# A change to a kernel

A Trainium2 kernel in raw Bass. Each change is traced through the code before it is run; then its result is given, and at the end why.

## The kernel

This version passes the check below. Parts that the changes do not touch are left out, as marked.

~~~python
import numpy as np
import concourse.bass as bass
from concourse import mybir
from contextlib import ExitStack
FP32 = mybir.dt.float32
BF16 = mybir.dt.bfloat16
INT32 = mybir.dt.int32
ALU = mybir.AluOpType
ACT = mybir.ActivationFunctionType
AX = mybir.AxisListType
P = 128
D = 128
TOK = 256
TILES = TOK // P
HEADS = 16
HD = D // HEADS
PAIRS = HEADS // 2
# ... lines 18 to 27 left out
VW = 32
class Slots:
    def __init__(self, first):
        self.shifts1 = 1
        self.shifts0 = 11 if first else 9
        self.v = 14 if first else 4
        self.xt = 0 if first else 12
# ... lines 35 to 42 stand in the diff
    def __init__(self, half, odd):
        self.half, self.odd = half, odd
    def plus(self, k):
        n = self.odd + k
        return Batch(self.half + n // 2 if n // 2 else self.half, n % 2)
    def number(self):
        return self.half * 2 + self.odd if self.odd else self.half * 2
def wait(eng, sem, count):
    if isinstance(count, int) and count <= 0:
        return
    eng.wait_ge(sem, count)
# ... lines 54 to 58 left out
def steps(eng, n, ahead, behind, step):
    def peeled(i):
        step(Batch(i // 2, i % 2), lambda k: 0 <= i + k < n)
    start = max(2, behind + behind % 2)
    end = start + (n - ahead - start) // 2 * 2
    for i in range(-ahead, start):
        peeled(i)
    with eng.Fori(start // 2, end // 2) as half:
        step(Batch(half, 0), lambda k: True)
        step(Batch(half, 1), lambda k: True)
    for i in range(end, n + behind):
        peeled(i)
def times(i, k, n):
    if isinstance(i.half, int):
        return max(0, min(n, 2 * i.half + i.odd + k + 1))
    assert i.odd + k + 1 > -2, "a loop's first step is 2 or later, and no wait is for less than one"
    return i.half * 2 + (i.odd + k + 1)
# ... lines 76 to 83 left out
class Core:
    def __init__(self, nc, ctx, n):
        self.nc, self.ctx, self.n = nc, ctx, n
        sb = self.sb
        self.bank = [ctx.enter_context(nc.psum_tensor(f"bank{k}", [P, BANK], FP32)) for k in range(8)]
        self.x_all = sb("x_all", [P, n, TILES, D])
        self.x_all_loads = 4
        self.x_all_loaded = self.sem("x_all_loaded")
        self.xh_all = sb("xh_all", [P, n, TILES, D])
        self.ident = sb("ident", [P, P])
# ... lines 94 to 97 left out
        self.b0_out = sb("b0_out", [P, D])
# ... lines 99 to 105 left out
        self.mix = sb("mix", [P, HEADS, D])
# ... lines 107 to 111 left out
        self.ln_shift = sb("ln_shift", [P, 2, TILES])
        self.minus_half = sb("minus_half", [P, 2, TILES])
        self.k_stack = [sb(f"k_stack{k}", [P, PAIRS, TOK], BF16) for k in range(2)]
        self.q_stack = [sb(f"q_stack{k}", [P, 2, PAIRS, TOK], BF16) for k in range(2)]
    def sb(self, name, shape, dt=FP32):
        return self.ctx.enter_context(self.nc.sbuf_tensor(name, shape, dt))
    def sem(self, name):
        return self.ctx.enter_context(self.nc.semaphore(name))
def prepare(nc, core, w):
    bank = core.bank
    with ExitStack() as ctx:
        def sb(name, shape, dt=FP32):
            return ctx.enter_context(nc.sbuf_tensor(name, shape, dt))
        def sem(name):
            return core.sem(name)
# ... lines 127 to 129 left out
        raw_mix = sb("raw_mix", [1, HEADS * HEADS])
# ... lines 131 to 134 left out
        scaled = sb("scaled", [P, 3, 3, D])
# ... lines 136 to 154 left out
        scaled_ready = sem("scaled_ready")
# ... lines 156 to 159 left out
        with nc.Block() as block:
            @block.sync
            def _(sp):
# ... lines 163 to 170 left out
                to = core.x_all[:, :, :, :].rearrange("p b t d -> p (b t) d")
# ... lines 172 to 192 left out
            def _(dve):
# ... lines 194 to 207 left out
                dve.tensor_copy(core.ident_bf[:, :], core.ident[:, :])
                dve.wait_ge(load_ffn0, 32)
                for k, raw in enumerate((raw_fc, raw_proj)):
                    dve.tensor_reduce(totals[:, k:k + 1], raw[:, :, :], op=ALU.add, axis=AX.XY,
                                      apply_absolute_value=True).then_inc(sums_ready, 1)
                dve.wait_ge(gamma_total, 1)
                dve.tensor_scalar(gamma[:, :], bank[7][:, 0:2], 1.0 / (4 * P * D), 1e-6,
                                  ALU.mult, ALU.add).then_inc(gamma_step, 1)
                dve.wait_ge(gamma_step, 1)
                dve.tensor_scalar(bounds[:, 0, :], gamma[:, :], 0.5, None, ALU.mult).then_inc(gamma_step, 1)
                dve.tensor_scalar(bounds[:, 1, :], gamma[:, :], -0.5, None, ALU.mult).then_inc(gamma_step, 1)
# ... lines 219 to 229 left out
                dve.tensor_scalar(scaled[:, :, :, :].rearrange("p a c d -> p (a c d)"),
                                  raw_int[:, :, :, :].rearrange("p a c d -> p (a c d)"), float(np.float32(1.0 / 127.0)), None,
                                  ALU.mult).then_inc(scaled_ready, 1)
# ... lines 233 to 244 left out
                dve.tensor_copy(core.b0_out[:, :], bank[1][:, 384:512])
                mixed = bank[1][:, 128:384].rearrange("p (g h) -> p h g", h=HEADS)
                for d in range(HD):
                    dve.tensor_copy(core.mix[:, :, :].rearrange("p h (g d) -> p h g d", d=HD)[:, :, :, d], mixed)
# ... lines 249 to 255 left out
                for k, to in enumerate((core.w1_gate, core.w1_up, core.w1_down)):
                    dve.tensor_copy(to[:, :, :].rearrange("p c d -> p (c d)"), bank[4 + k][:, 0:3 * D])
            @block.tensor
            def _(pe):
                pe.wait_ge(ident_step, 2)
                pe.wait_ge(load_attn, 32)
                for t in range(3):
                    pe.transpose(bank[0][:, t * D:(t + 1) * D], raw_qkv[:, t, :], core.ident[:, :])
                pe.transpose(bank[0][:, 3 * D:4 * D], raw_out[:, :], core.ident[:, :]).then_inc(attn_turned, 1)
                pe.wait_ge(consts_ready, 1)
                pe.wait_ge(load_rest, 16 * 9)
                pe.transpose(bank[1][:, 0:10], raw_rows[:, :], core.ident[0:10, 0:10])
# ... lines 268 to 271 left out
                for k in range(2):
                    pe.wait_ge(ternary_ready, k + 1)
                    for c in range(4):
                        last = pe.transpose(bank[2 + k][:, c * D:(c + 1) * D], ternary[:, k, c, :], core.ident[:, :])
                    last.then_inc(ffn0_turned, 1)
                pe.wait_ge(scaled_ready, 1)
                for k in range(3):
                    for c in range(3):
                        last = pe.transpose(bank[4 + k][:, c * D:(c + 1) * D], scaled[:, k, c, :], core.ident[:, :])
                last.then_inc(ffn1_turned, 1)
def attention(nc, core, layer, x_dram, scratch):
    n = core.n
    first = layer == 0
    sides = 2 if first else 1
    scale = float(1.0 / np.sqrt(np.float32(HD))) if first else 1.0
    half_heads = HEADS // 2
    s1 = core.bank[0:2]
    s2 = core.bank[2:4]
    pv = core.bank[4:6]
    m0, m1 = core.bank[6], core.bank[7]
    groups = HEADS // 4
    slots = Slots(first)
    with ExitStack() as ctx:
        def sb(name, shape, dt=FP32):
            return ctx.enter_context(nc.sbuf_tensor(f"{name}_{layer}", shape, dt))
        def sem(name):
            return core.sem(f"{name}_{layer}")
# ... lines 299 to 304 left out
        shifts = sb("shifts", [P, TILES, 2, half_heads], BF16)
        shift_rows = [sb(f"shift_rows{k}", [half_heads, TOK], BF16) for k in range(2)]
        probs = sb("probs", [P, RING, TILES, TOK])
        added = sb("added", [P, TILES, D]) if first else None
        y = sb("y", [P, TILES, D])
        stats = sb("stats", [P, TILES, 6])
        moments = sb("moments", [P, TILES, 2])
        shifted_var = sb("shifted_var", [P, TILES])
        rstd = sb("rstd", [P, TILES])
        o_t = sb("o_t", [P, TOK])
        if first:
            values = [sb(f"values{k}", [P, TILES, HEADS, VW]) for k in range(2)]
            heads_t = [sb(f"heads_t{k}", [P, groups, TOK]) for k in range(2)]
            recips = sb("recips", [P, 2, TILES, half_heads])
            o = sb("o", [P, TILES, D])
            x_v = sb("x_v", [P, TOK])
        else:
# ... lines 322 to 328 stand in the diff
        xt_ready = sem("xt_ready")
        x_v_ready = sem("x_v_ready")
        qk_in_psum = sem("qk_in_psum")
        qk_taken = sem("qk_taken")
# ... lines 333 to 336 left out
        var_ready = sem("var_ready")
# ... lines 338 to 342 left out
        values_ready = sem("values_ready")
        max_in_psum = sem("max_in_psum")
        max_done = sem("max_done")
        shifts_in_psum = sem("shifts_in_psum")
        shift_rows_ready = sem("shift_rows_ready")
        shifted = [sem(f"shifted{k}") for k in range(2)]
        s_in_psum = sem("s_in_psum")
# ... lines 350 to 355 stand in the diff
        ot_in_psum = sem("ot_in_psum")
        ot_ready = sem("ot_ready")
        out_in_psum = sem("out_in_psum")
        added_ready = sem("added_ready")
        y_ready = sem("y_ready")
        stats_ready = sem("stats_ready")
        moments_ready = sem("moments_ready")
        rstd_ready = sem("rstd_ready")
        x_ready = sem("x_ready")
        def stack_rows(parity):
            return slice(parity * HEAD_ROWS, (parity + 1) * HEAD_ROWS)
        with nc.Block() as block:
            @block.sync
            def _(sp):
                source = x_dram.rearrange("b (t p) d -> b p t d", p=P) if first else None
                def shift_rows_in(b, hf):
                    wait_apart(sp, shift_rows_ready, b.number() * 2 + (hf + 1))
# ... lines 373 to 375 left out
                def stack_in(b, i, on, hf):
                    if on(0):
                        wait_apart(sp, s_in_psum, i.number() * HEADS + half_heads * (hf + 1))
                    prs = slice(4 * hf, 4 * hf + 4)
                    for parity in range(2):
                        for side, to in ((0, core.k_stack[b.odd][stack_rows(parity), prs, :]),
                                         (1, core.q_stack[b.odd][stack_rows(parity), parity, prs, :])):
                            src = scratch[side, :, parity * 64:(parity + 1) * 64, :].rearrange(
                                "s (d r) n -> s d r n", r=PAIRS)[:, :, prs, :].rearrange("s d r n -> s d (r n)")
                            sp.dma_start(to.rearrange("q r n -> q (r n)"), src).then_inc(stacked[hf], 16)
                def step(i, on):
                    if on(4):
                        b = i.plus(4)
                        wait_apart(sp, xt_in_psum, times(i, 2, n))
                        src = source[b.number(), :, :, :] if first else core.xh_all[:, b.number(), :, :]
                        sp.dma_start(x_in[b.odd][:, :, :], src).then_inc(x_loaded[b.odd], 16)
                    if on(0):
                        shift_rows_in(i, 1)
                    if on(2):
                        b = i.plus(2)
                        wait_apart(sp, parts_ready, times(i, 2, n))
                        wait_apart(sp, stacked[0], times(i, 1, n) * 64)
                        wait_apart(sp, stacked[1], times(i, 1, n) * 64)
                        for s, m in RUNS:
                            k = K_PART[s]
                            src = parts[:, k:k + 1, sides - 1, :]
                            if m > 1:
                                src = src.broadcast_to([P, m, TOK])
                            sp.dma_start(scratch[0, s:s + m, :, :].rearrange("s r n -> r s n"), src).then_inc(parts_written, 16)
                            sp.dma_start(scratch[1, s:s + m, :, :].rearrange("s r n -> r s n"),
                                         parts[:, Q_PART[s]:Q_PART[s] + m, 0, :]).then_inc(parts_written, 16)
                        wait_apart(sp, parts_written, times(i, 2, n) * (32 * len(RUNS)))
                        stack_in(b, i, on, 0)
                    if on(1):
                        shift_rows_in(i.plus(1), 0)
                    if on(2):
                        stack_in(i.plus(2), i, on, 1)
# ... lines 413 to 443 stand in the diff
                    if first:
                        pool.tensor_tensor(exact[:, :, :], turned[:, :, 0, :], turned[:, :, 1, :], op=ALU.add).then_inc(exact_ready, 1)
                        pool.wait_ge(exact_ready, times(b, 0, n))
                    wait(pool, parts_written, times(b, -1, n) * (32 * len(RUNS)))
                    pool.tensor_tensor(parts[:, 0, :, :], exact[:, :, :], zeros, op=ALU.add).then_inc(part0_ready, 1)
                    pool.wait_ge(part0_ready, times(b, 0, n))
                    pool.tensor_tensor(rest[:, :, :], exact[:, :, :], parts[:, 0, :, :], op=ALU.subtract).then_inc(rest_ready, 1)
                    pool.wait_ge(rest_ready, times(b, 0, n))
# ... lines 452 to 458 stand in the diff
                    act.wait_ge(shifts_in_psum, b.number() * 2 + (hf + 1))
                    wait(act, shifted[hf], b.number() * 32)
                    act.activation(shift_rows[hf][:, :], m0[:, :].bitcast(BF16)[0:half_heads, 0:TOK], ACT.Copy).then_inc(shift_rows_ready, 1)
# ... lines 462 to 467 stand in the diff
                            shift_rows_out(i, 1)
                        if s == 3 and first and on(-1):
                            take_heads(i.plus(-1), 3)
                        if s == slots.v and on(1):
                            b = i.plus(1)
                            act.wait_ge(v_in_psum, times(i, 1, n))
                            if first:
                                wait(act, pv_done, times(i, -1, n) * groups)
                                act.activation(values[b.odd][:, :, :, 0:HD],
# ... lines 477 to 483 stand in the diff
                        if s == slots.ot and on(-1):
                            act.wait_ge(ot_in_psum, times(i, -1, n))
                            act.activation(o_t[:, :], m1[:, 0:TOK], ACT.Copy).then_inc(ot_ready, 1)
                        if s == slots.shifts0 and on(1):
                            shift_rows_out(i.plus(1), 0)
                        if s == slots.xt and first and on(1):
                            act.activation(x_v[:, :], x_t[i.plus(1).odd][:, :], ACT.Copy).then_inc(x_v_ready, 1)
                        if s == slots.xt and on(3):
                            b = i.plus(3)
                            act.wait_ge(xt_in_psum, times(i, 3, n))
                            if first:
                                wait(act, x_v_ready, times(i, 1, n))
                                act.activation(x_t[b.odd][:, :], m1[:, 0:TOK], ACT.Copy).then_inc(xt_ready, 1)
                            else:
                                act.activation(x_t[b.odd][:, :], m1[:, 0:TOK], ACT.Identity, scale=core.cols[:, 8:9],
                                               bias=core.cols[:, 9:10]).then_inc(xt_ready, 1)
                        if on(0):
                            act.wait_ge(s_in_psum, i.number() * HEADS + (s + 1))
                            if first and s % 4 == 0:
                                wait(act, pv_done, i.number() * groups + (s // 4 - 1))
                            if not first:
# ... lines 505 to 524 stand in the diff
                    dve.wait_ge(heads_in_psum, times(i, -2, n) * 2 + (2 - k))
                    dve.reciprocal(recips[:, k, :, :], heads_of(k)[:, :, :, HD]).then_inc(recips_ready, 1)
                def scale_heads(i, k):
                    dve.wait_ge(recips_ready, times(i, -2, n) * 2 + (2 - k))
                    dve.tensor_tensor(o[:, :, k * 64:(k + 1) * 64].rearrange("p t (h d) -> p t h d", d=HD),
                                      heads_of(k)[:, :, :, 0:HD],
                                      recips[:, k, :, :].unsqueeze(3).broadcast_to([P, TILES, half_heads, HD]),
# ... lines 532 to 545 stand in the diff
                            b = i.plus(1)
                            hf, col = s // half_heads, s % 2 * 4 + s // 2 % 4
# ... lines 548 to 555 stand in the diff
                            side = int(s == slots.k)
                            dve.wait_ge(qk_in_psum, times(i, 2, n) * 2 + (side + 1))
                            wait(dve, exact_ready, times(i, 2, n))
                            dve.tensor_tensor(turned[:, side, :, :], (m1, m0)[side][:, :].rearrange("p (v n) -> p v n", v=2),
                                              core.rope[:, :, :], op=ALU.mult).then_inc(qk_taken, 1)
                        if not first and s == slots.q and on(3):
                            dve.wait_ge(qk_in_psum, times(i, 3, n))
                            wait(dve, rest_ready, times(i, 2, n))
                            dve.tensor_copy(exact[:, 0, :], m1[:, 0:TOK]).then_inc(qk_taken, 1)
                        if s == slots.out and on(-1):
                            b = i.plus(-1)
                            wait(dve, x_ready, times(i, -2, n) * TILES)
                            if first:
                                dve.wait_ge(added_ready, times(i, -1, n))
                            dve.wait_ge(out_in_psum, times(i, -1, n))
                            dve.tensor_tensor(y[:, :, :], m1[:, 0:TOK].rearrange("p (t d) -> p t d", t=TILES),
                                              added[:, :, :] if first else core.x_all[:, b.number(), :, :],
                                              op=ALU.add).then_inc(y_ready, 1)
                        if s == slots.out + 1 and on(-1):
                            wait_apart(dve, y_ready, times(i, -1, n))
                            for t in range(TILES):
                                dve.bn_stats(stats[:, t, :], y[:, t, :]).then_inc(stats_ready, 1)
                        if s == slots.out + 2 and on(-1):
                            wait_apart(dve, var_ready, times(i, -2, n))
                            wait_apart(dve, stats_ready, times(i, -1, n) * TILES)
                            for t in range(TILES):
                                dve.bn_aggr(moments[:, t, :], stats[:, t, :]).then_inc(moments_ready, 1)
                        if s == slots.norm and on(-slots.norm_lag):
                            b = i.plus(-slots.norm_lag)
                            dve.wait_ge(rstd_ready, times(b, 0, n))
                            dve.wait_ge(moments_ready, times(b, 0, n) * TILES)
                            for t in range(TILES):
                                dve.tensor_scalar(core.x_all[:, b.number(), t, :], y[:, t, :], moments[:, t, 0:1],
                                                  rstd[:, t:t + 1], ALU.subtract, ALU.mult).then_inc(x_ready, 1)
                for v in values:
# ... lines 591 to 594 left out
                if first:
                    for k, v in enumerate(values):
                        dve.wait_ge(ones_ready, k + 1)
                        dve.memset(v[:, :, :, HD:HD + 1], 1.0).then_inc(ones_ready, 1)
                steps(dve, n, 3, slots.norm_lag, step)
            @block.tensor
            def _(pe):
                def shifts_turned(b, hf):
                    pe.wait_ge(max_done, b.number() * HEADS + half_heads * (hf + 1))
                    for t in range(TILES):
                        last = pe.transpose(m0[:, :].bitcast(BF16)[0:half_heads, t * P:(t + 1) * P], shifts[:, t, hf, :],
                                            core.ident_bf[:, :])
                    last.then_inc(shifts_in_psum, 1)
                def products_by_group(b, g, t):
                    if t == 0:
                        if g == 0:
                            pe.wait_ge(v_taken, b.number() + 1)
                        pe.wait_ge(exp_done, b.number() * HEADS + 4 * (g + 1))
                        wait(pe, pv_taken, b.number() * groups + (g - 1))
                    for a in range(4):
                        h = 4 * g + a
                        last = pe.matmul(pv[g % 2][VW * a:VW * (a + 1), 0:TOK], values[b.odd][:, t, h, :],
                                         probs[:, h % RING, t, :], start=(t == 0), stop=(t == TILES - 1),
                                         skip_group_check=True)
                    if t == TILES - 1:
# ... lines 620 to 628 stand in the diff
                                             values[b.odd][:, t, h, :], start=(t == 0), stop=(t == TILES - 1))
                    last.then_inc(pv_done, 1)
                def step(i, on):
                    for s in range(HEADS):
                        if s == slots.shifts1 and on(0):
                            pe.wait_ge(shift_rows_ready, i.number() * 2 + 1)
# ... lines 635 to 637 left out
                        if s == slots.v and on(1):
                            b = i.plus(1)
                            if first:
                                pe.wait_ge(x_v_ready, times(i, 1, n))
                                wait(pe, shift_rows_ready, b.number() * 2 + 1)
# ... lines 643 to 646 left out
                            for t in range(TILES):
                                last = pe.matmul(m0[:, t * P:(t + 1) * P], x_turned[:, t * P:(t + 1) * P], w_v,
                                                 start=True, stop=True)
                            last.then_inc(v_in_psum, 1)
                        if s in slots.heads and on(-1):
                            b = i.plus(-1)
                            k = slots.heads.index(s)
                            pe.wait_ge(pv_taken, times(i, -1, n) * groups)
# ... lines 655 to 657 left out
                            else:
                                wait(pe, qk_taken, times(i, 3, n) * 2 - 1)
                                wait(pe, y_ready, times(i, -2, n))
                            for t in range(TILES):
                                for g in range(2):
                                    last = pe.transpose((m0, m1)[k][:, (2 * t + g) * P:(2 * t + g + 1) * P],
                                                        heads_t[b.odd][:, 2 * k + g, t * P:(t + 1) * P], core.ident[:, :])
                            last.then_inc(heads_in_psum, 1)
                        if s == slots.ot and on(-1):
                            b = i.plus(-1)
# ... lines 668 to 679 stand in the diff
                                wait(pe, o_ready, times(i, -1, n) * 2)
                                wait(pe, qk_taken, times(i, 3, n) * 2)
                            else:
                                wait(pe, v_taken, times(i, 1, n))
                            wait(pe, shift_rows_ready, times(i, 0, n) * 2)
                            shifts_turned(i.plus(1), 0)
                        if s == slots.out and on(-1):
                            pe.wait_ge(ot_ready, times(i, -1, n))
                            w_out = core.w0_out if first else core.w1_out
                            for t in range(TILES):
                                last = pe.matmul(m1[:, t * P:(t + 1) * P], o_t[:, t * P:(t + 1) * P], w_out[:, :],
                                                 start=True, stop=True)
                            last.then_inc(out_in_psum, 1)
                        if s == slots.xt and on(3):
                            b = i.plus(3)
                            pe.wait_ge(x_loaded[b.odd], (b.half + 1) * 16)
                            wait(pe, y_ready, times(i, -2 if first else -1, n))
                            wait(pe, qk_taken, times(i, 2, n) * sides)
                            for t in range(TILES):
                                last = pe.transpose(m1[:, t * P:(t + 1) * P], x_in[b.odd][:, t, :], core.ident[:, :])
                            last.then_inc(xt_in_psum, 1)
                        if s in (slots.q, slots.k) and on(3):
                            b = i.plus(3)
                            side = int(s == slots.k)
# ... lines 704 to 709 left out
                            if first:
                                for v in range(2):
                                    last = pe.matmul((m1, m0)[side][:, v * TOK:(v + 1) * TOK], core.w0_qk[:, side, v, :],
                                                     x_t[b.odd][:, :], start=True, stop=True)
                            else:
                                last = pe.matmul(m1[:, 0:TOK], core.w1_qk[:, :], x_t[b.odd][:, :], start=True, stop=True)
                            last.then_inc(qk_in_psum, 1)
                        if on(0):
                            b = i
                            if s % half_heads == 0:
                                pe.wait_ge(shifted[s // half_heads], b.number() * 32 + 32)
                            wait(pe, exp_done, b.number() * HEADS + (s - 1))
                            for t in range(TILES):
                                last = pe.matmul(s2[s % 2][:, t * TOK:(t + 1) * TOK],
                                                 core.k_stack[b.odd][0:SHIFT_ROW + 1, s // 2, t * P:(t + 1) * P],
                                                 core.q_stack[b.odd][0:SHIFT_ROW + 1, s % 2, s // 2, :], start=True, stop=True)
                            last.then_inc(s_in_psum, 1)
                        if on(1):
                            b = i.plus(1)
                            if s % half_heads == 0:
                                pe.wait_ge(stacked[s // half_heads], b.number() * 64 + 64)
                            wait(pe, max_done, b.number() * HEADS + (s - 1))
                            for t in range(TILES):
                                last = pe.matmul(s1[s % 2][:, t * TOK:(t + 1) * TOK],
                                                 core.q_stack[b.odd][0:PAIR_ROWS, s % 2, s // 2, t * P:(t + 1) * P],
                                                 core.k_stack[b.odd][0:PAIR_ROWS, s // 2, :], start=True, stop=True)
                            last.then_inc(max_in_psum, 1)
# ... lines 737 to 744 left out
                        elif on(-1):
                            products_of_head(i.plus(-1), s + HEADS - 2)
                pe.wait_ge(ones_ready, 4 if first else 2)
                steps(pe, n, 3, 1, step)
def ffn0(nc, core):
# ... lines 750 to 754 left out
    with ExitStack() as ctx:
        def sb(name, shape, dt=FP32):
            return ctx.enter_context(nc.sbuf_tensor(f"{name}_f0", shape, dt))
        def sem(name):
            return core.sem(f"{name}_f0")
# ... lines 760 to 778 left out
        y_ready = sem("y_ready")
        y_scaled_ready = sem("y_scaled_ready")
        x_ready = sem("x_ready")
        h_sems, y_sems = ({k: sem(f"{v}_{k}") for k in ("stats", "moments", "var", "rstd")} for v in "hy")
        def measure(dve, before, used, sems, source, stats, moments):
# ... lines 784 to 788 left out
            for t in range(TILES):
                dve.bn_aggr(moments[:, t, :], stats[:, t, :]).then_inc(sems["moments"], 1)
        with nc.Block() as block:
            @block.sync
            def _(sp):
                def step(i, on):
                    if on(4):
                        b = i.plus(4)
                        wait_apart(sp, xt_in_psum, times(i, 2, n))
                        sp.dma_start(x_in[b.odd][:, :, :], core.x_all[:, b.number(), :, :]).then_inc(x_loaded[b.odd], 16)
                steps(sp, n, 4, 0, step)
            @block.gpsimd
            def _(pool):
                def step(i, on):
                    if on(2):
                        pool.wait_ge(h_sems["moments"], times(i, 2, n) * TILES)
                        pool.tensor_tensor(h_var[:, :], h_moments[:, :, 1], core.ln_shift[:, 0, :], op=ALU.add).then_inc(h_sems["var"], 1)
                        pool.wait_ge(h_sems["var"], times(i, 2, n))
                        pool.tensor_tensor(h_rstd[:, :], h_var[:, :], core.minus_half[:, 0, :], op=ALU.pow).then_inc(h_sems["rstd"], 1)
                    if on(0):
                        pool.wait_ge(y_sems["moments"], times(i, 0, n) * TILES)
                        pool.tensor_tensor(y_scaled[:, :, :], y_moments[:, :, 1].unsqueeze(1).broadcast_to([P, 2, TILES]),
                                           core.ln_scale[:, :, :], op=ALU.mult).then_inc(y_scaled_ready, 1)
                        pool.wait_ge(y_scaled_ready, times(i, 0, n))
                        pool.tensor_tensor(y_var[:, :, :], y_scaled[:, :, :], core.ln_shift[:, :, :], op=ALU.add).then_inc(y_sems["var"], 1)
                        pool.wait_ge(y_sems["var"], times(i, 0, n))
                        pool.tensor_tensor(y_rstd[:, :, :], y_var[:, :, :], core.minus_half[:, :, :], op=ALU.pow).then_inc(y_sems["rstd"], 1)
                steps(pool, n, 2, 0, step)
            @block.scalar
            def _(act):
                def step(i, on):
                    if on(3):
                        b = i.plus(3)
                        act.wait_ge(xt_in_psum, times(i, 3, n))
                        wait(act, up_in_psum, times(i, 1, n) * TILES)
                        act.activation(x_t[b.odd][:, :], xt_bank[:, 0:TOK], ACT.Copy).then_inc(xt_ready, 1)
                    if on(0):
                        for c in range(chunks):
                            if c % 2 == 0:
                                act.wait_ge(turned_in_psum, times(i, -1, n) * 2 + (c // 2 + 1))
                            act.activation(h_t[:, c, :], turn_banks[c // 2][:, c % 2 * TOK:(c % 2 + 1) * TOK], ACT.Identity,
                                           scale=core.cols[:, c:c + 1], bias=core.cols[:, 4 + c:5 + c]).then_inc(h_t_ready, 1)
                    if on(2):
                        b = i.plus(2)
                        wait(act, h_norm_ready, times(i, 0, n) * TILES)
                        for t in range(TILES):
                            act.wait_ge(up_in_psum, times(i, 1, n) * TILES + (t + 1))
                            act.activation(h[b.odd][:, t, :], up_banks[b.odd][t][:, :], ACT.Gelu).then_inc(h_ready, 1)
                steps(act, n, 3, 0, step)
            @block.vector
            def _(dve):
                def step(i, on):
                    if on(1):
                        b = i.plus(1)
                        dve.wait_ge(h_sems["rstd"], times(i, 1, n))
                        dve.wait_ge(h_sems["moments"], times(i, 1, n) * TILES)
# ... lines 845 to 849 left out
                        dve.wait_ge(y_sems["rstd"], times(i, -1, n))
                        dve.wait_ge(y_sems["moments"], times(i, -1, n) * TILES)
# ... lines 852 to 870 left out
            def _(pe):
                def step(i, on):
                    if on(3):
# ... lines 874 to 876 left out
                        for t in range(TILES):
                            last = pe.transpose(xt_bank[:, t * P:(t + 1) * P], x_in[b.odd][:, t, :], core.ident[:, :])
                        last.then_inc(xt_in_psum, 1)
                    if on(0):
                        pe.wait_ge(h_norm_ready, times(i, 0, n) * TILES)
                        wait(pe, h_t_ready, times(i, -1, n) * chunks)
                        for k in range(2):
                            for c in range(2):
                                for t in range(TILES):
                                    last = pe.transpose(turn_banks[k][:, (2 * c + t) * P:(2 * c + t + 1) * P],
# ... lines 887 to 896 left out
                    if on(0):
                        pe.wait_ge(h_t_ready, times(i, 0, n) * chunks)
                        wait(pe, y_ready, times(i, -1, n))
                        for t in range(TILES):
                            for c in range(chunks):
                                last = pe.matmul(out_bank[:, t * P:(t + 1) * P], h_t[:, c, t * P:(t + 1) * P],
# ... lines 903 to 905 left out
def ffn1(nc, core, out):
# ... lines 907 to 911 left out
    with ExitStack() as ctx:
        def sb(name, shape, dt=FP32):
            return ctx.enter_context(nc.sbuf_tensor(f"{name}_f1", shape, dt))
        def sem(name):
            return core.sem(f"{name}_f1")
# ... lines 917 to 922 left out
        moments = sb("moments", [P, TILES, 2])
        var = sb("var", [P, TILES])
        rstd = sb("rstd", [P, TILES])
# ... lines 926 to 933 left out
        y_ready = sem("y_ready")
        stats_ready = sem("stats_ready")
        moments_ready = sem("moments_ready")
        var_ready = sem("var_ready")
        rstd_ready = sem("rstd_ready")
        x_out_ready = sem("x_out_ready")
        stored = [sem(f"stored{k}") for k in range(2)]
        with nc.Block() as block:
            @block.sync
            def _(sp):
                def step(i, on):
                    if on(3):
                        b = i.plus(3)
                        wait_apart(sp, xt_in_psum, times(i, 1, n))
                        sp.dma_start(x_in[b.odd][:, :, :], core.x_all[:, b.number(), :, :]).then_inc(x_loaded[b.odd], 16)
                    if on(-1):
                        b = i.plus(-1)
                        wait_apart(sp, x_out_ready, times(i, -1, n) * TILES)
                        sp.dma_start(out_v[b.number(), :, :, :], x_out[b.odd][:, :, :]).then_inc(stored[b.odd], 16)
# ... lines 953 to 957 left out
                def step(i, on):
                    if on(0):
                        pool.wait_ge(moments_ready, times(i, 0, n) * TILES)
                        pool.tensor_tensor(var[:, :], moments[:, :, 1], core.ln_shift[:, 0, :], op=ALU.add).then_inc(var_ready, 1)
                        pool.wait_ge(var_ready, times(i, 0, n))
                        pool.tensor_tensor(rstd[:, :], var[:, :], core.minus_half[:, 0, :], op=ALU.pow).then_inc(rstd_ready, 1)
# ... lines 964 to 966 left out
                def step(i, on):
                    if on(2):
                        b = i.plus(2)
                        act.wait_ge(xt_in_psum, times(i, 2, n))
                        wait(act, up_in_psum, times(i, 0, n) * chunks)
                        act.activation(x_t[b.odd][:, :], xt_bank[:, 0:TOK], ACT.Copy).then_inc(xt_ready, 1)
                    if on(1):
                        b = i.plus(1)
                        wait(act, h_ready, times(i, 0, n) * chunks)
                        for c in range(chunks):
                            act.wait_ge(up_in_psum, times(i, 0, n) * chunks + (c + 1))
                            act.activation(gate[:, c, :], up_banks[b.odd][c][:, 0:TOK], ACT.Silu).then_inc(gate_ready, 1)
# ... lines 979 to 1011 left out
                def step(i, on):
                    if on(2):
                        b = i.plus(2)
                        pe.wait_ge(x_loaded[b.odd], (b.half + 1) * 16)
                        wait(pe, xt_ready, times(i, 1, n))
                        for t in range(TILES):
                            last = pe.transpose(xt_bank[:, t * P:(t + 1) * P], x_in[b.odd][:, t, :], core.ident[:, :])
                        last.then_inc(xt_in_psum, 1)
                    if on(1):
                        b = i.plus(1)
                        pe.wait_ge(xt_ready, times(i, 1, n))
                        wait(pe, h_ready, times(i, -1, n) * chunks)
                        for c in range(chunks):
                            pe.matmul(up_banks[b.odd][c][:, 0:TOK], core.w1_gate[:, c, :], x_t[b.odd][:, :], start=True, stop=True)
                            pe.matmul(up_banks[b.odd][c][:, TOK:2 * TOK], core.w1_up[:, c, :], x_t[b.odd][:, :],
                                      start=True, stop=True).then_inc(up_in_psum, 1)
                    if on(0):
                        pe.wait_ge(h_ready, times(i, 0, n) * chunks)
                        wait(pe, y_ready, times(i, -1, n))
                        for t in range(TILES):
                            for c in range(chunks):
                                last = pe.matmul(out_bank[:, t * P:(t + 1) * P], h_t[i.odd][:, c, t * P:(t + 1) * P],
                                                 core.w1_down[:, c, :], start=(c == 0), stop=(c == chunks - 1))
                        last.then_inc(out_in_psum, 1)
# ... lines 1036 to 1040 left out
def build(nc, x, weights, out):
    n = x.shape[0]
    scratch = nc.dram_tensor("score_parts", (2, SLOTS, P, TOK), BF16, kind="Internal").ap()
# ... lines 1044 to 1046 left out
        core = Core(nc, ctx, n)
# ... lines 1048 to 1068 left out
~~~

## The check

Each version is built for the chip and then run in the instruction-level simulator with its race detector on. The run must end, and the outputs must be finite and agree with the reference within bounds. A version can fail by a data race, a semaphore race, a deadlock, NaN or inf, wrong values, a read of memory that it has not written, or a refusal by the build. The simulator fills memory that was never written with NaN and refuses most reads of bytes that still belong to an earlier tile.

## Change 1, to the kernel above

~~~diff
--- before.py
+++ after.py
@@ -35,8 +35,8 @@
         self.q = 3 if first else 15
         self.k = 4 if first else None
         self.heads = (7, 6) if first else ()
-        self.ot = 10 if first else 6
-        self.out = 13 if first else 9
+        self.ot = 10 if first else 7
+        self.out = 13 if first else 10
         self.norm, self.norm_lag = (2, 2) if first else (14, 1)
         self.split = 3 if first else 2
 class Batch:
@@ -322,7 +322,10 @@
             v_in = sb("v_in", [P, TILES, D])
             values = [sb(f"values{k}", [P, TILES, HEADS, D + 1]) for k in range(2)]
             recips = sb("recips", [P, 2, TILES])
-            o_sum = [sb(f"o_sum{k}", [P, TILES, D]) for k in range(2)]
+            o_even = [sb(f"o_even{k}", [P, TILES, D]) for k in range(2)]
+            o_odd = [sb(f"o_odd{k}", [P, TILES, D]) for k in range(2)]
+            scaled = sb("scaled", [P, 4, TILES, D])
+            o = sb("o", [P, TILES, D])
         ones_ready = sem("ones_ready")
         x_loaded = [sem(f"x_loaded{k}") for k in range(2)]
         xt_in_psum = sem("xt_in_psum")
@@ -350,6 +353,8 @@
         exp_done = sem("exp_done")
         pv_done = sem("pv_done")
         pv_taken = sem("pv_taken")
+        scaled_ready = sem("scaled_ready")
+        odd_added = sem("odd_added")
         heads_in_psum = sem("heads_in_psum")
         recips_ready = sem("recips_ready")
         o_ready = sem("o_ready")
@@ -413,31 +418,55 @@
                 steps(sp, n, 4, 0, step)
             @block.gpsimd
             def _(pool):
-                def step(i, on):
-                    if not first and on(slots.split):
-                        split(i.plus(slots.split))
-                    if first and on(-1):
-                        b = i.plus(-1)
-                        pool.wait_ge(core.x_all_loaded, 16 * core.x_all_loads)
-                        wait(pool, y_ready, times(i, -2, n))
-                        pool.tensor_tensor(added[:, :, :], core.x_all[:, b.number(), :, :],
-                                           core.b0_out[:, :].unsqueeze(1).broadcast_to([P, TILES, D]),
-                                           op=ALU.add).then_inc(added_ready, 1)
-                    if first and on(slots.split):
-                        split(i.plus(slots.split))
-                    if not first and on(1):
-                        b = i.plus(1)
+                def add_bias(i):
+                    pool.wait_ge(core.x_all_loaded, 16 * core.x_all_loads)
+                    wait(pool, y_ready, times(i, -2, n))
+                    pool.tensor_tensor(added[:, :, :], core.x_all[:, i.plus(-1).number(), :, :],
+                                       core.b0_out[:, :].unsqueeze(1).broadcast_to([P, TILES, D]),
+                                       op=ALU.add).then_inc(added_ready, 1)
+                def mix_values(i, t, k):
+                    if t == 0 and k == 0:
                         pool.wait_ge(v_taken, times(i, 1, n))
                         wait(pool, pv_done, times(i, -1, n) * HEADS)
-                        for t in range(TILES):
-                            pool.tensor_tensor(values[b.odd][:, t, :, 0:D], core.mix[:, :, :],
-                                               v_in[:, t, :].unsqueeze(1).broadcast_to([P, HEADS, D]),
-                                               op=ALU.mult).then_inc(values_ready, 1)
+                    heads = slice(k * half_heads, (k + 1) * half_heads)
+                    pool.tensor_tensor(values[i.plus(1).odd][:, t, heads, 0:D], core.mix[:, heads, :],
+                                       v_in[:, t, :].unsqueeze(1).broadcast_to([P, half_heads, D]),
+                                       op=ALU.mult).then_inc(values_ready, 1)
+                def add_odd(b, h):
+                    pool.wait_ge(scaled_ready, (b.number() * half_heads + (h + 1) // 2) * TILES)
+                    wait(pool, odd_added, b.number() * half_heads + (h - 3) // 2)
+                    pool.tensor_tensor(o_odd[b.odd][:, :, :], o_odd[b.odd][:, :, :], scaled[:, h // 2 % 4, :, :],
+                                       op=ALU.add).then_inc(odd_added, 1)
+                def add_both(b):
+                    pool.wait_ge(pv_taken, (b.number() + 1) * (half_heads * TILES))
+                    wait(pool, odd_added, b.number() * half_heads + (half_heads - 1))
+                    wait(pool, ot_in_psum, times(b, -1, n))
+                    pool.tensor_tensor(o[:, :, :], o_even[b.odd][:, :, :], o_odd[b.odd][:, :, :], op=ALU.add).then_inc(o_ready, 1)
+                def norm_factor(i):
+                    pool.wait_ge(moments_ready, times(i, -1, n) * TILES)
+                    pool.tensor_tensor(shifted_var[:, :], moments[:, :, 1], core.ln_shift[:, 0, :], op=ALU.add).then_inc(var_ready, 1)
+                    pool.wait_ge(var_ready, times(i, -1, n))
+                    pool.tensor_tensor(rstd[:, :], shifted_var[:, :], core.minus_half[:, 0, :], op=ALU.pow).then_inc(rstd_ready, 1)
+                def step0(i, on):
                     if on(-1):
-                        pool.wait_ge(moments_ready, times(i, -1, n) * TILES)
-                        pool.tensor_tensor(shifted_var[:, :], moments[:, :, 1], core.ln_shift[:, 0, :], op=ALU.add).then_inc(var_ready, 1)
-                        pool.wait_ge(var_ready, times(i, -1, n))
-                        pool.tensor_tensor(rstd[:, :], shifted_var[:, :], core.minus_half[:, 0, :], op=ALU.pow).then_inc(rstd_ready, 1)
+                        add_bias(i)
+                    if on(slots.split):
+                        split(i.plus(slots.split))
+                    if on(-1):
+                        norm_factor(i)
+                def step1(i, on):
+                    for s in range(HEADS):
+                        if s % 2 and s >= 5 and on(0):
+                            add_odd(i, s - 2)
+                        if s == 1 and on(-1):
+                            add_odd(i.plus(-1), HEADS - 1)
+                            add_both(i.plus(-1))
+                        if s == 2 and on(slots.split):
+                            split(i.plus(slots.split))
+                        if s in (4, 6, 8, 10) and on(1):
+                            mix_values(i, (s - 4) // 4, s // 2 % 2)
+                        if s == slots.out + 3 and on(-1):
+                            norm_factor(i)
                 def split(b):
                     zeros = core.zeros[:, :].unsqueeze(1).broadcast_to([P, sides, TOK])
                     pool.wait_ge(qk_taken, times(b, 0, n) * sides)
@@ -452,7 +481,7 @@
                     pool.tensor_tensor(parts[:, 1, :, :], rest[:, :, :], zeros, op=ALU.add).then_inc(part1_ready, 1)
                     pool.wait_ge(part1_ready, times(b, 0, n))
                     pool.tensor_tensor(parts[:, 2, :, :], rest[:, :, :], parts[:, 1, :, :], op=ALU.subtract).then_inc(parts_ready, 1)
-                steps(pool, n, slots.split, 1, step)
+                steps(pool, n, slots.split, 1, step0 if first else step1)
             @block.scalar
             def _(act):
                 def shift_rows_out(b, hf):
@@ -462,6 +491,16 @@
                 def take_heads(b, g):
                     act.wait_ge(pv_done, b.number() * groups + (g + 1))
                     act.activation(heads_t[b.odd][:, g, :], pv[g % 2][:, 0:TOK], ACT.Copy).then_inc(pv_taken, 1)
+                def scale_head(b, h):
+                    act.wait_ge(recips_ready, b.number() * HEADS + (h + 1))
+                    if h > 8:
+                        wait(act, odd_added, b.number() * half_heads + (h - 9) // 2)
+                    else:
+                        wait(act, odd_added, b.number() * half_heads - 1)
+                    for t in range(TILES):
+                        to = o_odd[b.odd][:, t, :] if h == 1 else scaled[:, h // 2 % 4, t, :]
+                        act.activation(to, pv[h % 2][:, t * (D + 1):t * (D + 1) + D], ACT.Copy,
+                                       scale=recips[:, h % 2, t:t + 1]).then_inc(scaled_ready, 1)
                 def step(i, on):
                     for s in range(HEADS):
                         if s == slots.shifts1 and on(0):
@@ -477,7 +516,7 @@
                                                m0[:, 0:TOK].rearrange("p (t h d) -> p t h d", t=TILES, d=HD),
                                                ACT.Copy).then_inc(v_taken, 1)
                             else:
-                                wait(act, values_ready, times(i, 0, n) * TILES)
+                                wait(act, values_ready, times(i, 0, n) * (2 * TILES))
                                 act.activation(v_in[:, :, :].rearrange("p t d -> p (t d)"), m0[:, 0:TOK], ACT.Copy).then_inc(v_taken, 1)
                         if s in (7, 11, 15) and first and on(0):
                             take_heads(i, (s - 7) // 4)
@@ -505,20 +544,22 @@
                                 wait(act, pv_done, i.number() * HEADS + (s + 1 - RING))
                             act.activation(probs[:, s % RING, :, :].rearrange("p t n -> p (t n)"), s2[s % 2][:, :], ACT.Exp,
                                            scale=scale).then_inc(exp_done, 1)
+                        if not first and s % 2 and on(0 if s > 1 else -1):
+                            scale_head(i if s > 1 else i.plus(-1), (s - 2) % HEADS)
                 steps(act, n, 3, 1, step)
             @block.vector
             def _(dve):
                 def sum_head(b, h):
                     dve.wait_ge(recips_ready, b.number() * HEADS + (h + 1))
-                    wait(dve, pv_taken, (b.number() * HEADS + h) * TILES)
+                    wait(dve, pv_taken, (b.number() * half_heads + h // 2) * TILES)
                     for t in range(TILES):
                         part = pv[h % 2][:, t * (D + 1):t * (D + 1) + D]
                         if h == 0:
-                            dve.tensor_scalar(o_sum[b.odd][:, t, :], part, recips[:, h % 2, t:t + 1], None,
+                            dve.tensor_scalar(o_even[b.odd][:, t, :], part, recips[:, h % 2, t:t + 1], None,
                                               ALU.mult).then_inc(pv_taken, 1)
                         else:
-                            dve.scalar_tensor_tensor(o_sum[b.odd][:, t, :], part, recips[:, h % 2, t:t + 1],
-                                                     o_sum[b.odd][:, t, :], op0=ALU.mult, op1=ALU.add).then_inc(pv_taken, 1)
+                            dve.scalar_tensor_tensor(o_even[b.odd][:, t, :], part, recips[:, h % 2, t:t + 1],
+                                                     o_even[b.odd][:, t, :], op0=ALU.mult, op1=ALU.add).then_inc(pv_taken, 1)
                 def heads_of(k):
                     return (m0, m1)[k][:, :].rearrange("p (t h c) -> p t h c", t=TILES, c=VW)
                 def recip_heads(i, k):
@@ -532,14 +573,14 @@
                                       op=ALU.mult).then_inc(o_ready, 1)
                 def recip_head(b, h):
                     dve.wait_ge(pv_done, b.number() * HEADS + (h + 1))
+                    if h % 2:
+                        wait(dve, scaled_ready, (b.number() * half_heads + h // 2) * TILES)
+                    else:
+                        wait(dve, pv_taken, (b.number() * half_heads + h // 2) * TILES)
                     sums = pv[h % 2][:, 0:TILES * (D + 1)].rearrange("p (t c) -> p t c", t=TILES)[:, :, D]
                     dve.reciprocal(recips[:, h % 2, :], sums).then_inc(recips_ready, 1)
                 def step(i, on):
                     for s in range(HEADS):
-                        lagged, h = (i, s - 3) if s >= 3 else (i.plus(-1), s + HEADS - 3)
-                        summing = not first and (on(0) if s >= 3 else on(-1))
-                        if summing:
-                            recip_head(lagged, h)
                         if s in slots.heads and on(-1):
                             recip_heads(i, slots.heads.index(s))
                         if on(1):
@@ -548,8 +589,11 @@
                             dve.wait_ge(max_in_psum, b.number() * HEADS + (s + 1))
                             dve.tensor_reduce(shifts[:, :, hf, col], s1[s % 2][:, :].rearrange("p (t n) -> p t n", t=TILES),
                                               op=ALU.max, axis=AX.X, negate=True).then_inc(max_done, 1)
-                        if summing:
-                            sum_head(lagged, h)
+                        if not first and on(0 if s >= 2 else -1):
+                            b, h = (i, s - 2) if s >= 2 else (i.plus(-1), s + HEADS - 2)
+                            recip_head(b, h)
+                            if h % 2 == 0:
+                                sum_head(b, h)
                         if s in slots.heads and on(-1):
                             scale_heads(i, slots.heads.index(s))
                         if first and s in (slots.q, slots.k) and on(3):
@@ -620,9 +664,9 @@
                         last.then_inc(pv_done, 1)
                 def products_of_head(b, h):
                     if h == 0:
-                        pe.wait_ge(values_ready, b.number() * TILES + TILES)
+                        pe.wait_ge(values_ready, (b.number() + 1) * (2 * TILES))
                     pe.wait_ge(exp_done, b.number() * HEADS + (h + 1))
-                    wait(pe, pv_taken, (b.number() * HEADS + (h - 1)) * TILES)
+                    wait(pe, scaled_ready if h % 2 else pv_taken, (b.number() * half_heads + h // 2) * TILES)
                     for q in range(TILES):
                         for t in range(TILES):
                             last = pe.matmul(pv[h % 2][:, q * (D + 1):(q + 1) * (D + 1)], probs[:, h % RING, t, q * P:(q + 1) * P],
@@ -668,12 +712,11 @@
                             if first:
                                 pe.wait_ge(o_ready, times(i, -1, n) * 2)
                             else:
-                                pe.wait_ge(pv_taken, times(i, -1, n) * (HEADS * TILES))
+                                pe.wait_ge(o_ready, times(i, -1, n))
                                 wait(pe, qk_taken, times(i, 2, n))
                                 wait(pe, y_ready, times(i, -2, n))
                             for t in range(TILES):
-                                src = o[:, t, :] if first else o_sum[b.odd][:, t, :]
-                                last = pe.transpose(m1[:, t * P:(t + 1) * P], src, core.ident[:, :])
+                                last = pe.transpose(m1[:, t * P:(t + 1) * P], o[:, t, :], core.ident[:, :])
                             last.then_inc(ot_in_psum, 1)
                         if s == slots.shifts0 and on(1):
                             if first:
~~~

### Trace

1. The hunks, in order.
 - Slots: layer 1's `ot` goes 6→7 and `out` 9→10. These are m1 slots on PE, ACT and DVE.
 - Buffers: `o_sum` is replaced by `o_even` and `o_odd` (2 x 1 KiB each), `scaled` (4 KiB) and `o` (1 KiB).
 - Semaphores: `scaled_ready` and `odd_added` are new.
 - Pool: `step` becomes `step0` or `step1`. Value mixing is cut into half-heads, and `add_odd`, `add_both` and `norm_factor` are added.
 - ACT: `scale_head` is new for odd heads, and the `values_ready` factor becomes 2*TILES.
 - DVE: `sum_head` runs only for even heads. `recip_head` runs for all of them at lag 2, with new waits.
 - PE: the `values_ready` count is changed, the wait before a product goes by parity, and the o transpose waits on `o_ready`.

2. Growth of space and names. Per partition, the new buffers take 2+2+4+1 KiB against 2 KiB before, so +7 KiB. The value of n and several buffers are left out, so no total can be formed. The names `scaled_1` and `scaled_ready_1` differ from the `scaled` and `scaled_ready` of `prepare`, because `attention` appends the layer.

3. Operands. `scale_head` is an ACT Copy from PSUM to SBUF with a [P,1] scale. All operands of `add_odd`, `add_both` and `mix_values` are in SBUF, so GpSimd never touches PSUM. DVE's `scalar_tensor_tensor` has one PSUM tensor input, as before.

4. Value mixing. At s=4,6,8,10, `(s - 4) // 4` gives t=0,0,1,1 and `s // 2 % 2` gives k=0,1,0,1, so all four quarters are written. That is 4 increments of `values_ready` per batch. PE waits for `(b.number() + 1) * (2 * TILES)` = 4 for batch 0 and 8 for batch 1. ACT's wait before rewriting `v_in` is `times(i, 0, n) * (2 * TILES)`: at i=0, batch 1 waits for 4. At i=1, batch 2 rewrites values[0] after `pv_done >= times(1,-1)*16 = 16`. These agree.

5. PSUM banks pv[0] and pv[1]. Could PE overwrite head 1 before ACT has read it? For h=3, PE waits for `scaled_ready >= (0*8+1)*2 = 2`, which is both tiles of head 1. For h=2 it waits for `pv_taken >= 2`, both tiles of head 0. ACT reads pv[1] only after `recips_ready >= h+1`, so DVE's reciprocal of that bank has finished. The bank is never held by two engines at once. `recips` slot 1 is rewritten at h=3 only after `scaled_ready >= 2`, and slot 0 at h=2 after `pv_taken >= 2`.

6. The `scaled` ring in batch 0. Head 1 goes to `o_odd` directly. Heads 3,5,7 take slots 1,2,3; head 9 takes slot 0; heads 11,13,15 take slots 1,2,3. Head 11 reuses the slot of head 3 and waits for `odd_added >= (11-9)//2 = 1`, the add of head 3. Head 15 waits for 3, the add of head 7. The ring is guarded in batch 0.

7. The pool's first read of `o_odd`: `add_odd(0, 3)` waits for `scaled_ready >= (0 + 2) * 2 = 4`. Heads 1 and 3 are then written, both tiles each. Later adds wait for `(h-3)//2` earlier ones: h=5 waits for 1, h=15 waits for 6. The read-modify-write chain is ordered by its own semaphore.

8. How many times does `odd_added` rise in one batch? The calls are `if s % 2 and s >= 5 and on(0): add_odd(i, s - 2)`, so s=5,7,9,11,13,15 give h=3,5,7,9,11,13: six. At the next step's s=1 comes `add_odd(i.plus(-1), HEADS - 1)`, h=15: one. The total is 7. Head 1 has no add. `add_both` increments `o_ready`, not `odd_added`. The semaphore's name is new in this diff, so no unchanged left-out line can increment it.

9. The waits use a stride of `half_heads` = 16//2 = 8 per batch. Batch 0's `add_both` waits for 0*8 + 7 = 7, and 7 is reached. For batch 1, `add_odd(1, 3)` waits for `1*8 + (3-3)//2` = 8.

10. Does anything raise the value from 7 to 8 before that? The pool's order at i=1 (a peeled trip, since start = 2) is:
 - s=1: `add_odd(0, 15)` brings the value to 7, and `add_both(0)` passes.
 - s=2: split, if on.
 - s=4: the first mix.
 - s=5: `add_odd(1, 3)`, which waits for 8.
 The only instruction that could make the eighth increment is this same `tensor_tensor(...).then_inc(odd_added, 1)`, behind its own wait. The value stays at 7.

11. Is the wait skipped? `wait` returns early only for an int count of 0 or less. Here `Batch(0, 1).number()` = 1 and the count is the int 8, so `wait_ge` is emitted. The trip needs `0 <= 1 < n`, that is n of 2 or more. The exact n is left out, but the input is loaded in 4 pieces and the pipeline is built around a loop over pairs of batches, so n=1 is not plausible.

12. What stops with it. ACT's h=1,3,5,7 of batch 1 wait for 8-1 = 7 and pass. Its h=9 waits for 8+0 = 8 and blocks at s=11. The pool never mixes the remaining quarters of batch 2's values and never gives batch 1's `o_ready` = 2, so PE's `pe.wait_ge(o_ready, times(i, -1, n))` at i=2 blocks. Nothing downstream can free the pool.

13. Can batch 0 block or race earlier? The o transpose at i=1, s=7 needs `o_ready >= 1`, given by the pool's s=1 from ACT's head 15 at its own s=1, so there is no cycle. `o` is rewritten only after `ot_in_psum >= times(b, -1, n)`, and batch 0 needs none. `norm_factor` at s=13 follows DVE's bn_aggr at s=12 and precedes norm at s=14. It shows no separate fault; at i=1 the pool is already stopped.

14. Weighing. Batch 0's accesses are closed by the waits in steps 4 to 7, and no earlier race appears. The stride mismatch, 7 increments against 8 per batch, blocks the pool at the second batch of layer 1 on every schedule. The forecast is a hang.

Verdict before the run: it deadlocks (chance of passing: 3 in 100).

### Result

The version deadlocked.

~~~text
DeadlockException: Deadlock detected!
simulate(): machine quiescent with 34 timeline(s) still parked — deadlock:
  core 0 I-4601: parked on SemWait { wait: SyncWait { sync_type: semaphore, id: 210, ant_name: Some("s_in_psum_1"), wait_mode: sem_ge_imm, wait_value: Some(32), wait_reg: None }, receive_overhead_ns: 0 }
  core 0 I-4888: parked on SemWait { wait: SyncWait { sync_type: semaphore, id: 215, ant_name: Some("odd_added_1"), wait_mode: sem_ge_imm, wait_value: Some(8), wait_reg: None }, receive_overhead_ns: 35 }
  core 0 I-5343: parked on SemWait { wait: SyncWait { sync_type: semaphore, id: 215, ant_name: Some("odd_added_1"), wait_mode: sem_ge_imm, wait_value: Some(8), wait_reg: None }, receive_overhead_ns: 8 }
  core 0 I-6344: parked on SemWait { wait: SyncWait { sync_type: semaphore, id: 212, ant_name: Some("pv_done_1"), wait_mode: sem_ge_imm, wait_value: Some(28), wait_reg: None }, receive_overhead_ns: 11 }
  core 0 I-7833: parked on SemWait { wait: SyncWait { sync_type: semaphore, id: 214, ant_name: Some("scaled_ready_1"), wait_mode: sem_ge_imm, wait_value: Some(26), wait_reg: None }, receive_overhead_ns: 29 }
[cut]
~~~

## Trying a fix

Steps 8 to 12 found it: both waits of I-4888 and I-5343 for `odd_added_1` at 8 fit `add_odd(1, 3)` and `scale_head(1, 9)`. Every wait on `odd_added` needs stride `half_heads - 1`; `scale_head`'s early branch then needs the whole previous batch, with no `- 1`.

~~~diff
--- before.py
+++ after.py
@@ -435,10 +435,10 @@
                 def add_odd(b, h):
                     pool.wait_ge(scaled_ready, (b.number() * half_heads + (h + 1) // 2) * TILES)
-                    wait(pool, odd_added, b.number() * half_heads + (h - 3) // 2)
+                    wait(pool, odd_added, b.number() * (half_heads - 1) + (h - 3) // 2)
                     pool.tensor_tensor(o_odd[b.odd][:, :, :], o_odd[b.odd][:, :, :], scaled[:, h // 2 % 4, :, :],
                                        op=ALU.add).then_inc(odd_added, 1)
                 def add_both(b):
                     pool.wait_ge(pv_taken, (b.number() + 1) * (half_heads * TILES))
-                    wait(pool, odd_added, b.number() * half_heads + (half_heads - 1))
+                    wait(pool, odd_added, b.number() * (half_heads - 1) + (half_heads - 1))
                     wait(pool, ot_in_psum, times(b, -1, n))
                     pool.tensor_tensor(o[:, :, :], o_even[b.odd][:, :, :], o_odd[b.odd][:, :, :], op=ALU.add).then_inc(o_ready, 1)
@@ -495,7 +495,7 @@
                     act.wait_ge(recips_ready, b.number() * HEADS + (h + 1))
                     if h > 8:
-                        wait(act, odd_added, b.number() * half_heads + (h - 9) // 2)
+                        wait(act, odd_added, b.number() * (half_heads - 1) + (h - 9) // 2)
                     else:
-                        wait(act, odd_added, b.number() * half_heads - 1)
+                        wait(act, odd_added, b.number() * (half_heads - 1))
                     for t in range(TILES):
                         to = o_odd[b.odd][:, t, :] if h == 1 else scaled[:, h // 2 % 4, t, :]
~~~

Batch 1 now waits from 7, which head 15 of batch 0 supplies. Head 11 still waits for the add of head 3, and head 7 for the previous batch's head 15, so the ring stays guarded. The even heads' and `scaled_ready` counts stay at 16 per batch. The risks are a multiplication by 7 of a loop value and a later race or cycle that the hang hid; neither shows in the printed lines. Chance of passing: 85 in 100.

The patched version passed the check.

The run confirms that `odd_added` was the only fault the check met; the patched version was not run on a chip. It cures the fault and keeps the whole change. The try's "needs the whole previous batch" holds for head 7 alone: head 3 needs all but two adds, head 5 all but one. So heads 3 and 5 wait for adds that their slots do not need; by the code, `b.number() * (half_heads - 1) + (h - 7) // 2` would follow the slots of heads 3, 5 and 7 (not run). It would also be enough for head 1, which writes `o_odd` and needs only the `add_both` of two batches before.

## Why change 1 failed

The deciding rule comes from the code: a count waited for must be reached by increments that do not stand behind that wait. Before the change, DVE summed every head and raised `pv_taken` for each one, so the stride `HEADS * TILES` matched. A chip would hang too (not run); the Trainium skill's page "Debugging Trainium Hangs" lists unsatisfiable semaphore waits as a usual cause.

The trace in hindsight. The forecast was right. Steps 8 to 10 decided it.

Step 12 is false in one part: "PE's `pe.wait_ge(o_ready, times(i, -1, n))` at i=2 blocks". PE never reaches i=2. By the code it parks in trip 1, at s=13, on head 11's `scaled_ready` wait for (8 + 5)*2 = 26; the message prints that wait, but not its engine or trip. The same step's ACT block at head 9, s=11, is correct.

Step 11 guessed that n exceeds 1, because n is left out; the parked waits for 8 settle that. The space total left open in step 2 stopped neither the build nor the patched version, which passed.

To carry over. When the count of a wait grows by a stride per batch, count the increments that one batch really makes and compare that with the stride in every wait, trying the second batch as well as the first. An element that skips the increment, as head 1 does here, makes the true stride smaller than the number of elements.
